# A change to a kernel

A Trainium2 kernel in Tile. Each change is traced through the code before it is run; then its result is given, and at the end why.

## The kernel

This version passes the check below. Parts that the changes do not touch are left out, as marked.

~~~python
from contextlib import ExitStack
import concourse.bass as bass
import concourse.tile as tile
from concourse import mybir
from concourse.masks import make_identity
from concourse._compat import with_exitstack
FP = mybir.dt.float32
FR = mybir.dt.float32r
AF = mybir.ActivationFunctionType
ALU = mybir.AluOpType
AX = mybir.AxisListType
PSUM = bass.MemoryType.PSUM
DRAM = bass.MemoryType.DRAM
P = 128
D = 512
NC = 4
T = 64
LK = 1601
LP = 1602
NKV = 8
G = 4
NT = 13
TAIL = LK - 12 * P
BLK = [(0, 384), (384, 384), (768, 384), (1152, 450)]
LB = 3
DIN = 1024
NCH = 8
NST = 16
HO = 1360
H8 = 170
NDN = 11
ISC = 128.0 ** -0.5
LAST_STAGE = 6
PINNED = ("vector", "scalar", "gpsimd")
WOB = 3
KVB, OB, MB = 4, 1, 1
VB, SB = 16, 11
VPLAN = ((), (0,), (1, 2), (3,), (4, 5), (6,), (7,), (8,), (9, 10), (11,), (12,), ())
KPLAN = (1, 2, None, 3, None, 0)
CPLAN = (0, 1, 2, None, None, 3)
AVPLAN = ((), (), (0, 1, 2, 3), (4, 5, 6, 7), (8, 9, 10, 11), (12,))
EXPLAN = ((0,), (1, 2), (3,), (4, 5), (6,), ())
BUFS = {"a2": 5, "lv": 3, "bc": 1, "xpad": 1, "b2": 5, "b4": 2, "w2": 3, "xr": 2}
BUFS_TAIL = {"a2": 6, "du": 2, "bc": 2, "xpad": 4, "s4": 11, "kb": 3, "b2": 8, "b4": 3, "w2": 12, "xr": 2}
def rows_of(t):
    return TAIL if t == 12 else P
class Late:
    def __init__(self, kernel, eng):
        self.kernel, self.tc, self.eng = kernel, kernel.tc, eng
    def __getattr__(self, name):
        f = getattr(self.eng, name)
        if not self.kernel.pinning:
            return f
        return lambda *a, **k: self.tc.keep_in_program_order(f(*a, **k))
class Side:
    def __init__(self, kernel, engines):
        self.nc = kernel.tc.nc
        self.late = {e: Late(kernel, getattr(self.nc, e)) for e in engines}
    def __getattr__(self, name):
        return self.late.get(name) or getattr(self.nc, name)
class Kernel:
    def __init__(self, ctx, tc, ins, out):
        self.ctx, self.tc, self.nc = ctx, tc, tc.nc
        self.i = ins
        self.out = out
        self.B = ins["x"].shape[0] // T
        self.n = 0
        self.pinning = True
        self.flush = False
    def nm(self, s):
        self.n += 1
        return f"{s}_{self.n}"
    def sb(self, tag, shape, dt=FP, bufs=None, pool=None):
        if pool is None:
            pool, bufs = self.ca if tag in MAMBA_TAGS else self.cp, bufs or self.bufs.get(tag)
            if tag in REST and self.tp and not self.tail:
                pool, bufs, tag = self.tp, REST[tag], tag + "_r"
        return pool.tile(shape, dt, name=self.nm(tag), tag=tag, bufs=bufs)
    def split(self, hi, lo, src, bias=None, eng=None):
        nc = self.nc
        eng = eng or nc.vector
        if bias is None:
            nc.scalar.copy(hi, src)
            eng.tensor_tensor(lo, src, hi.bitcast(FP), ALU.subtract)
        else:
            nc.scalar.activation(hi, src, AF.Identity, bias=bias)
            eng.scalar_tensor_tensor(lo, src, bias, hi.bitcast(FP), ALU.add, ALU.subtract)
    def rsqrt(self, out, v, eps, scale, pool, shape, big=None):
        nc = self.nc
        big = shape[1] > 1 if big is None else big
        w = self.sb("a2" if big else "rsq_w", shape, pool=None if big else pool)
        t = self.sb("a2" if big else "rsq_t", shape, pool=None if big else pool)
        eps = eps[: shape[0]]
        nc.scalar.activation(w, v, AF.Ln, bias=eps, scale=scale)
        nc.scalar.activation(w, w, AF.Exp, scale=-0.5)
        if big:
            nc.vector.tensor_scalar(t, v, scale, eps, ALU.mult, ALU.add)
            nc.vector.tensor_tensor(t, t, w, ALU.mult)
        else:
            nc.vector.scalar_tensor_tensor(t, v, eps, w, ALU.add, ALU.mult)
        nc.vector.scalar_tensor_tensor(t, t, -0.5, w, ALU.mult, ALU.mult)
        nc.vector.scalar_tensor_tensor(out, t, 1.5, w, ALU.add, ALU.mult)
    def recip(self, out, w):
        nc = self.nc
        nc.scalar.activation(out, w, AF.Ln)
        nc.scalar.activation(out, out, AF.Exp, scale=-1.0)
        nc.vector.tensor_tensor(w, w, out, ALU.mult)
        nc.vector.scalar_tensor_tensor(out, w, 2.0, out, ALU.subtract, ALU.mult, reverse0=True)
    def layernorm(self, out, x, n, pool):
        nc = self.nc
        st = self.sb("ln_st", [P, 6], pool=pool)
        mv = self.sb("ln_mv", [P, 2], pool=pool)
        rs = self.sb("ln_rs", [P, 1], pool=pool)
        nc.vector.bn_stats(st[:n], x)
        nc.vector.bn_aggr(mv[:n], st[:n])
        self.rsqrt(rs[:n], mv[:n, 1:2], self.eps5, 1.0, pool, [n, 1])
        nc.vector.tensor_scalar(out, x, mv[:n, 0:1], rs[:n], ALU.subtract, ALU.mult)
    def consts(self):
        nc, i = self.nc, self.i
        c = self.ctx.enter_context(self.tc.tile_pool(name="const", bufs=1))
        self.c = c
        self.ident = c.tile([P, P], FP, name="ident")
        make_identity(nc, self.ident)
        self.eps5 = c.tile([P, 1], FP, name="eps5")
        nc.gpsimd.memset(self.eps5, 1e-5)
        self.ones = c.tile([P, P], FP, name="ones")
        nc.gpsimd.memset(self.ones, 1.0)
        self.eps6 = c.tile([P, 1], FP, name="eps6")
        nc.gpsimd.memset(self.eps6, 1e-6)
        def ld(name, shape):
            t = c.tile(shape, FP, name="c_" + name)
            nc.sync.dma_start(out=t, in_=i[name])
            return t
        self.bq = ld("bq", [P, 32])
        self.bk = ld("bk", [P, NKV])
        self.bv = ld("bv", [P, NKV])
    def consts2(self):
        nc, i = self.nc, self.i
        c = self.c
        def ld(name, shape):
            t = c.tile(shape, FP, name="c_" + name)
            nc.sync.dma_start(out=t, in_=i[name])
            return t
        self.cw = ld("conv_w", [P, NCH, 4])
        self.cb = ld("conv_b", [P, NCH])
        self.bdt = ld("b_dt", [P, NCH])
        self.A = ld("A_log", [P, NCH, NST])
        self.Dp = ld("Dp", [P, NCH])
# ... lines 149 to 157 left out
    def scratch(self):
        d = self.ctx.enter_context(self.tc.tile_pool(name="scr", bufs=1, space=DRAM))
        self.d = d
        def t(name, shape):
            return d.tile(shape, FP, name="d_" + name)
        B = self.B
# ... lines 164 to 172 left out
        self.dn_s = [t(f"dn{c}", [P, D]) for c in range(NDN)]
        self.bc_s = [t(f"bc{g}", [32, P]) for g in range(B // 2)]
    def q_ln(self, p):
        nc, i = self.nc, self.i
        self.qp = p
        NQ = self.B * T
        self.qT = p.tile([P, 2, NC, NQ], FR, name="q_lnT", bufs=1)
# ... lines 180 to 203 left out
    def q_split(self, src, w, h=None):
        nc, p = self.nc, self.qp
        t = self.sb("q_w", [P, NC, w], pool=p, bufs=2)
        nc.sync.dma_start(out=t, in_=src)
        h = h or self.sb("q_wh", [P, 2, NC, w], FR, pool=p, bufs=2)
        self.split(h[:, 0], h[:, 1], t)
        return h
    def q_head(self, kv):
        nc, i, p = self.nc, self.i, self.qp
        NQ = self.B * T
        first = kv == 0
        wk = self.sb("wk", [P, 2, NC, P], FR, pool=self.xp, bufs=1) if first else None
        wk = self.q_split(i["Wk"][kv], P, wk)
# ... lines 217 to 245 left out
                wv = self.sb("wv", [P, 2, NC, 256], FR, pool=self.xp, bufs=1) if first else None
# ... lines 247 to 250 left out
    def x_ctx(self, b, k):
        nc = self.nc
        o, w = BLK[k]
        if k == LB:
            t = self.sb("cxt", [P, 2, NC, BLK[LB][1]], FR, pool=self.xp, bufs=1)
        else:
            t = self.sb("cxb", [P, 2, NC, BLK[0][1]], FR, pool=self.xp, bufs=3)
        for c in range(NC):
            st = self.sb("cst", [P, BLK[LB][1]], pool=self.xp, bufs=3)
            nc.sync.dma_start(out=st[:, :w], in_=self.i["ctxT"][b, c, :, o : o + w])
            self.split(t[:, 0, c, :], t[:, 1, c, :], st[:, :w], eng=nc.gpsimd)
        self.ctxb[(b, k)] = t
    def cblk(self, b, k):
        if (b, k) not in self.ctxb:
            self.x_ctx(b, k)
        return self.ctxb[(b, k)]
    def at(self, t):
        blk = min(t // 3, LB)
        return blk, (t - 3 * blk) * P
    def x_v(self, b, j, t):
        nc = self.nc
        if j not in self.wv_t:
            w = self.sb("wv", [P, 2, NC, 256], FR, pool=self.xp, bufs=1)
# ... lines 274 to 276 left out
        ps = self.px.tile([P, D], FP, name=self.nm("v_ps"), tag="kv", bufs=KVB)[:, :256]
# ... lines 278 to 288 left out
    def x_w(self, b, i):
        if (b, i) == (0, 0):
            self.wkt[(b, i)] = self.kpre[0]
            return
        w = self.sb("wk", [P, 2, NC, P], FR, pool=self.xp, bufs=1)
        self.nc.sync.dma_start(out=w.bitcast(FP), in_=self.wk_s[i])
        self.wkt[(b, i)] = w
    def x_q(self, b, i):
        q = self.sb("q", [P, 2, 256], FR, pool=self.xp, bufs=2)
        self.nc.sync.dma_start(out=q.bitcast(FP), in_=self.q_s[i][b].rearrange("p l g t -> p l (g t)"))
        self.q[(b, i)] = q
    def x_k(self, b, i, blk, w):
# ... lines 301 to 303 left out
        ps = self.px.tile([P, D], FP, name=self.nm("k_ps"), tag="kv", bufs=KVB)
# ... lines 305 to 312 left out
    def x_s(self, b, i, st):
        nc = self.nc
        q = self.q[(b, i)]
        S = self.S.setdefault((b, i), [])
# ... lines 317 to 319 left out
        for g in [(2 * st, 2 * st + 1)] + ([(12,)] if st == 5 else []):
            sp = self.px.tile([P, 2, 256], FP, name=self.nm("s_ps"), tag="kv", bufs=KVB)
# ... lines 322 to 338 left out
    def x_max(self, b, i):
        nc = self.nc
        m = self.mf.pop((b, i))
        ps = self.px.tile([P, 2, 256], FP, name=self.nm("m_ps"), tag="m", bufs=MB)
        for h in range(2):
            nc.tensor.transpose(ps[:, 0, h * P : (h + 1) * P], m[:, 0, h * P : (h + 1) * P], self.ident)
        col = self.sb("mc", [P, 2], pool=self.xp, bufs=2)
        nc.vector.tensor_reduce(col, ps[:, 0].rearrange("p (h k) -> p h k", k=P), AX.X, ALU.max, negate=True)
        self.mm[(b, i)] = (ps, col)
    def x_spread(self, b, i):
        ps, col = self.mm[(b, i)]
        for h in range(2):
            self.nc.tensor.matmul(
                ps[:, 1, h * P : (h + 1) * P], lhsT=col[:, h : h + 1].to_broadcast([P, P]), rhs=self.ident, start=True, stop=True
            )
    def x_exp(self, b, i, n):
        nc = self.nc
        ps = self.mm[(b, i)][0]
        S = self.S[(b, i)]
# ... lines 358 to 388 left out
    def x_av(self, b, i, ts):
        nc = self.nc
        if ts[0] == 0:
            self.o[(b, i)] = self.px.tile([P, 2, 256], FP, name=self.nm("o_ps"), tag="o", bufs=OB)
        ps = self.o[(b, i)]
        j, hc = i // 2, (i % 2) * P
        S = self.S[(b, i)]
        for t in ts:
            r = rows_of(t)
            nc.tensor.matmul(ps[:, 0], lhsT=self.v[(b, j, t)][:r, hc : hc + P], rhs=S[t // 2][:r, t % 2], start=t == 0, stop=t == NT - 1)
# ... lines 399 to 415 left out
            ot = self.sb("ot", [P, 1, G, 2, T], pool=self.xp, bufs=OTB)
            nc.scalar.activation(ot[:, 0, :, odd], oav, AF.Identity, bias=self.bv[:, i : i + 1])
        else:
            ot = self.sb("ot", [P, 2, G, 2, T], FR, pool=self.xp, bufs=OTB)
# ... lines 420 to 425 left out
    def x_wo(self, b, i):
        nc = self.nc
        if i == 0:
            x = self.xw.tile([P, D], FP, name=self.nm("x1"), tag="x1")
# ... lines 430 to 435 left out
        ot = self.ot.pop((b, i))
        ps = self.px.tile([P, D], FP, name=self.nm("w_ps"), tag="kv", bufs=KVB)
# ... lines 438 to 463 left out
        def k(u, blk):
            if u and (*u, blk) not in self.kt:
                self.kt[(*u, blk)] = self.x_k(*u, blk, self.wkt[u])
                return 2.13
            return 0
# ... lines 469 to 522 left out
    def total(self, src, tag):
        nc = self.nc
        n = src.shape[1]
        ps = self.acc()
        nc.tensor.matmul(ps[:, :n], lhsT=self.ones, rhs=src, start=True, stop=True)
        t = self.sb(tag, [P, n])
        nc.vector.tensor_copy(t, ps[:, :n])
        return t
    def prep(self):
        nc, i = self.nc, self.i
        self.consts2()
        def hilo(src, dst):
            w = self.sb("b2", [P, D])
            nc.sync.dma_start(out=w, in_=src)
            t = self.sb("b4", [P, 2, D], FR)
            self.split(t[:, 0], t[:, 1], w, eng=nc.gpsimd)
            nc.sync.dma_start(out=dst, in_=t.bitcast(FP))
# ... lines 540 to 544 left out
        for c in range(NC):
            w = self.sb("b2", [P, D])
            nc.sync.dma_start(out=w, in_=i["ffnT"][c])
            pos = self.sb("b2", [P, D])
            nc.vector.tensor_scalar(pos, w, 0.5, None, ALU.is_gt)
            nt = self.sb("b2", [P, D])
            nc.vector.scalar_tensor_tensor(nt, w, -0.5, pos, ALU.is_lt, ALU.subtract)
            t = self.sb("b4", [P, 2, D], FR)
            nc.scalar.activation(t[:, 0], nt, AF.Copy, scale=-1.0)
            nc.sync.dma_start(out=self.ffn_s[c], in_=t[:, 0].bitcast(FP))
            m = self.sb("b2", [P, D])
            nc.vector.tensor_tensor(m, t[:, 0].bitcast(FP), w, ALU.mult)
            nc.vector.tensor_reduce(acc[:, 0, c : c + 1], m, AX.X, ALU.add)
# ... lines 558 to 562 left out
        self.s_ffn = self.c.tile([P, 1], FP, name="s_ffn")
# ... lines 564 to 576 left out
        for m, name in enumerate(("w_gate", "w_up", "w_down")):
            for hf in range(2):
                w = self.sb("b2", [P, D])
                nc.sync.dma_start(out=w[:, :340], in_=i[name][:, hf * 340 : (hf + 1) * 340])
                r = self.sb("po_r", [P, 2])
# ... lines 582 to 586 left out
        self.oct = self.c.tile([P, 3], FP, name="s_oct")
        self.othr = self.c.tile([P, 2, 3], FP, name="s_othr")
# ... lines 589 to 593 left out
        def tern(m, src, sgn, dst, w, ko):
            wt = self.sb("b2", [P, D])
            nc.sync.dma_start(out=wt[:, :w], in_=src)
            pos = self.sb("b2", [P, D])
            nc.vector.tensor_scalar(pos[:, :w], wt[:, :w], self.othr[:, 0, m : m + 1], None, ALU.is_gt)
            nc.vector.scalar_tensor_tensor(pos[:, :w], wt[:, :w], self.othr[:, 1, m : m + 1], pos[:, :w], ALU.is_lt, ALU.subtract)
            t = self.sb("b2", [P, D], FR)
            o = ko[1]
            nk = w // o
# ... lines 603 to 618 left out
        for k in range(NKV):
            for g in range(G):
                hilo(i["Wo"][k * G + g], self.wo_s[k][:, g])
                yield 1.5
    def lnT(self, x, n, hl=True, tg="b2"):
        ln = self.sb(tg, [P, D])
        self.layernorm(ln, x, P, self.cp)
        return self.trT(ln, n, hl, tg)
    def trT(self, ln, n, hl=True, tg="b2"):
        nc = self.nc
        tp = self.acc().rearrange("p (c t) -> p c t", t=P)
        for c in range(NC):
            nc.tensor.transpose(tp[:, c, :], ln[:, c * P : (c + 1) * P], self.ident)
        if hl:
            r = self.sb("b4", [P, 2, NC, P], FR)
            self.split(r[:, 0], r[:, 1], tp)
            return lambda c, a: r[:, a, c, :]
        r = self.sb(tg, [P, NC, P], FP)
        nc.scalar.copy(r, tp)
        return lambda c, a: r[:, c, :]
    def acc(self):
        return self.pc.tile([P, D], FP, name=self.nm("acc"), tag="acc", bufs=self.accb)
    def silu(self, x, e, r):
        nc = self.nc
        nc.scalar.activation(e, x, AF.Exp, scale=-1.0)
        nc.vector.tensor_scalar(e, e, 1.0, 1e38, ALU.add, ALU.min)
        self.recip(r, e)
        nc.vector.tensor_tensor(x, x, r, ALU.mult)
    def lin(self, lt, wts, N=D, exact=False, tg="w2"):
        ps = self.acc()[:, :N]
        for c, w in enumerate(wts):
            self.mm3(ps, lambda a: lt(c, a), w, N, c == 0, c == len(wts) - 1, exact, tg)
        return ps
    def mm32(self, ps, x, wt, start, stop):
        w = self.sb("w2", [P, D])
        self.nc.sync.dma_start(out=w, in_=wt)
        self.nc.tensor.matmul(ps, lhsT=x, rhs=w, start=start, stop=stop)
    def mm3(self, ps, lhsT, wt, N, start, stop, exact=False, tg="w2"):
        nc = self.nc
        if exact:
# ... lines 659 to 672 left out
    def chain(self, gi, bs):
# ... lines 674 to 677 left out
        def ffn(x, xo):
            fb = self.sb("b2", [P, D])
            nc.sync.dma_start(out=fb, in_=i["ffn_b"])
            nc.gpsimd.tensor_tensor(fb, fb, x, ALU.add)
            ps = self.lin(self.lnT(x, n), self.ffn_s, exact=True)
            yield 6
            nc.vector.scalar_tensor_tensor(xo, ps, self.s_ffn, fb, ALU.mult, ALU.add)
            yield 3
# ... lines 686 to 688 left out
            lambda x, xo: self.xattn1(bs, x, xo),
            self.attn1,
            self.ffn1,
        ]
        for f in blocks[: LAST_STAGE - 1]:
            xo = self.sb("xr", [P, D])
            yield from f(x, xo)
            x = xo
        nc.sync.dma_start(out=self.out[r0 : r0 + n, :], in_=x)
    def mamba(self, gi, x, xo):
        nc, i = self.nc, self.i
        tail = self.tail
        lt = self.lnT(x, P, hl=False, tg="a2")
        u = self.sb(self.tv, [P, NCH, 2, T])
        gs = 2 if tail else 4
        def proj(m):
            w = self.sb(self.tw, [P, NC, P])
            nc.sync.dma_start(out=w, in_=i["W_inT"][m])
            ps = self.acc()
            for k in range(NC):
                nc.tensor.matmul(ps[:, :P], lhsT=w[:, k, :], rhs=lt(k, 0), start=k == 0, stop=k == NC - 1)
            return ps[:, :P].rearrange("p (b t) -> p b t", t=T)
        def gate(c, z):
            nc.scalar.copy(z[:, c % 4], proj(NCH + c))
            if c % gs == gs - 1:
                self.silu(z[:, c % 4 - gs + 1 : c % 4 + 1], self.sb("a2", [P, gs, 2, T]), self.sb("a2", [P, gs, 2, T]))
        for c in range(NCH):
            psv = proj(c)
            xp = self.sb("xpad", [P, 2, T + 3])
            nc.gpsimd.memset(xp[:, :, 0:3], 0.0)
            nc.scalar.copy(xp[:, :, 3:], psv)
            uc = u[:, c]
            nc.scalar.activation(uc, xp[:, :, 0:T], AF.Identity, bias=self.cb[:, c : c + 1], scale=self.cw[:, c, 0:1])
            if not tail:
                yield 1
            for t in range(1, 4):
                nc.vector.scalar_tensor_tensor(uc, xp[:, :, t : t + T], self.cw[:, c, t : t + 1], uc, ALU.mult, ALU.add)
            yield 2 if tail else 1
            if c % gs == gs - 1:
                self.silu(u[:, c - gs + 1 : c + 1], self.sb("a2", [P, gs, 2, T]), self.sb("a2", [P, gs, 2, T]))
                yield gs
        wx = self.sb(self.tw, [P, NCH, 64])
        nc.sync.dma_start(out=wx, in_=i["W_xT"])
        ps = self.acc()
        for c in range(NCH):
            nc.tensor.matmul(ps[:64, :P], lhsT=wx[:, c, :], rhs=u[:, c].rearrange("p b t -> p (b t)"), start=c == 0, stop=c == NCH - 1)
        sm = self.sb("sm", [64, P], bufs=1)
        nc.scalar.copy(sm, ps[:64, :P])
        sq = self.sb("a2", [64, P])
        nc.vector.tensor_tensor(sq, sm, sm, ALU.mult)
        ps2 = self.acc()
        nc.tensor.matmul(ps2[:64, :P], lhsT=self.rblk, rhs=sq, start=True, stop=True)
        rs = self.sb("a2", [64, P])
        self.rsqrt(rs, ps2[:64, :P], self.eps6, self.rmean, self.cp, [64, P])
        nc.vector.tensor_tensor(sm, sm, rs, ALU.mult)
        nc.sync.dma_start(out=self.bc_s[gi], in_=sm[32:64])
        yield 3
        if tail:
            z = self.sb(self.tv, [P, NCH, 2, T])
            for c in range(NCH):
                gate(c, z[:, c // 4 * 4 : c // 4 * 4 + 4])
                yield 1.5
        dt = self.sb(self.tv, [P, NCH, 2, T])
        for h in range(2):
            ps = self.acc()
            wdt = self.sb(self.tw, [32, D])
            nc.sync.dma_start(out=wdt, in_=i["W_dtT"][:, h * D : (h + 1) * D])
            for c in range(4):
                cs = slice(c * P, (c + 1) * P)
                nc.tensor.matmul(ps[:, cs], lhsT=wdt[:, cs], rhs=sm[:32], start=True, stop=True)
            for c in range(4):
                k = 4 * h + c
                nc.scalar.activation(dt[:, k], ps[:, c * P : (c + 1) * P].rearrange("p (b t) -> p b t", t=T), AF.Identity, bias=self.bdt[:, k : k + 1])
                if c % gs == gs - 1:
                    self.softplus(dt[:, k - gs + 1 : k + 1], [P, gs, 2, T], nc.vector if tail and k < SPV else nc.gpsimd)
                    yield gs * 2
        HS = self.hs
        nh = NST // HS
        dus = None if tail else self.sb(self.tv, [P, NCH, 2, T])
        def bcast(sh):
            bc = self.sb("bc", [P, 2, HS, 2, T])
            for a in range(2):
                r = a * NST + sh * HS
                nc.sync.dma_start(
                    out=bc[:, a].rearrange("p s b t -> p (s b t)"),
                    in_=self.bc_s[gi][r : r + HS].rearrange("r t -> (r t)")[None, :].to_broadcast([P, HS * P]),
                )
            return bc
        def scan(c, sh, bc):
            da = self.sb(self.td, [P, HS, 2, T])
            for s in range(HS):
                k = sh * HS + s
                nc.scalar.activation(da[:, s], dt[:, c], AF.Exp, scale=self.A[:, c, k : k + 1])
            nc.gpsimd.memset(da[:, :, :, 0:1], 0.0)
            du = dus[:, c]
            if sh == 0:
                nc.gpsimd.tensor_tensor(du, dt[:, c], u[:, c], ALU.mult)
            h = self.sb(self.ts, [P, HS, 2, T])
            nc.gpsimd.tensor_tensor(h, bc[:, 0], du[:, None].to_broadcast([P, HS, 2, T]), ALU.mult)
            yield 1
            hf, df = h.rearrange("p s b t -> p (s b t)"), da.rearrange("p s b t -> p (s b t)")
            nc.vector.tensor_tensor_scan(hf, df, hf, 0.0, ALU.mult, ALU.add)
            yield 1
            (nc.gpsimd if c % 2 else nc.vector).tensor_tensor(h, h, bc[:, 1], ALU.mult)
            yield 1
            y = da[:, 0]
            nc.vector.tensor_reduce(y.rearrange("p b t -> p (b t)"), h.rearrange("p s b t -> p (b t) s"), AX.X, ALU.add)
            nc.vector.scalar_tensor_tensor(u[:, c], u[:, c], self.Dp[:, c : c + 1] if sh == 0 else 1.0, y, ALU.mult, ALU.add)
            yield 1
        wps = None
        if tail:
            CS = 4
            bcs = [bcast(sh) for sh in range(nh)]
            das = [self.acc().rearrange("p (s b t) -> p s b t", s=CS, b=2) for _ in range(2)]
            for da in das:
                nc.scalar.activation(da[:, :, :, 0:1], self.ident[:, : 2 * CS].rearrange("p (s b o) -> p s b o", s=CS, o=1), AF.Copy, scale=0.0)
            hp = self.acc()
            yp = [self.acc() for _ in range(2)]
            wps = self.acc()
            def finish(c):
                uc = u[:, c]
                y = yp[c % 2][:, :P].rearrange("p (b t) -> p b t", t=T)
                nc.vector.scalar_tensor_tensor(uc, uc, self.Dp[:, c : c + 1], y, ALU.mult, ALU.add)
                nc.gpsimd.tensor_tensor(uc, uc, z[:, c], ALU.mult)
                self.mamba_out(c, uc, wps)
            for c in range(NCH):
                du = self.sb("du", [P, 2, T])
                nc.gpsimd.tensor_tensor(du, dt[:, c], u[:, c], ALU.mult)
                for k0 in range(0, NST, CS):
                    da = das[k0 // CS % 2]
                    for s in range(CS):
                        nc.scalar.activation(da[:, s, :, 1:], dt[:, c, :, 1:], AF.Exp, scale=self.A[:, c, k0 + s : k0 + s + 1])
                    bc, o = bcs[k0 // HS], k0 % HS
                    if o == 0:
                        h8 = self.sb(self.ts, [P, HS, 2, T])
                    h = h8[:, o : o + CS]
                    hf = h.rearrange("p s b t -> p (s b t)")
                    (nc.vector if c < HV else nc.gpsimd).tensor_tensor(h, bc[:, 0, o : o + CS], du[:, None].to_broadcast([P, CS, 2, T]), ALU.mult)
                    eng, hs = (nc.gpsimd, hf) if k0 == CS else (nc.vector, hp)
                    nc.vector.tensor_tensor_scan(hs, da.rearrange("p s b t -> p (s b t)"), hf, 0.0, ALU.mult, ALU.add)
                    eng.tensor_tensor(hf, hs, bc[:, 1, o : o + CS].rearrange("p s b t -> p (s b t)"), ALU.mult)
                    for s in range(CS):
                        nc.tensor.matmul(
                            yp[c % 2][:, :P], lhsT=self.ident, rhs=h[:, s].rearrange("p b t -> p (b t)"), start=k0 + s == 0, stop=k0 + s == NST - 1
                        )
                    if c and k0 == CS:
                        finish(c - 1)
                    yield 15 / 4
            finish(NCH - 1)
        else:
            for sh in range(nh):
                bc = bcast(sh)
                for c in range(NCH):
                    yield from scan(c, sh, bc)
            wps = self.acc()
            for c in range(NCH):
                if c % 4 == 0:
                    z = self.sb("a2", [P, 4, 2, T])
                gate(c, z)
                yield 0.8
                if c % 4 == 3:
                    uc = u[:, c - 3 : c + 1]
                    nc.vector.tensor_tensor(uc, uc, z, ALU.mult)
                    for k in range(c - 3, c + 1):
                        self.mamba_out(k, u[:, k], wps)
                        yield 1
        nc.vector.tensor_tensor(xo, wps, x, ALU.add)
    def mamba_out(self, c, uc, ps):
        yt = self.sb("a2", [P, 2, P], FR)
        self.split(yt[:, 0, :], yt[:, 1, :], uc.rearrange("p b t -> p (b t)"))
        self.mm3(ps, lambda a: yt[:, a, :], self.wout_s[c], D, c == 0, c == NCH - 1, tg=self.t4)
    def softplus(self, x, shape, eng):
        nc = self.nc
        z = self.sb("a2", shape)
        w = self.sb("a2", shape)
        l = self.sb("a2", shape)
        q = self.sb("a2", shape) if self.tail else w
        nc.scalar.activation(z, x, AF.Abs)
        nc.scalar.activation(z, z, AF.Exp, scale=-1.0)
        nc.vector.tensor_scalar(w, z, 1.0, None, ALU.add)
        nc.scalar.activation(l, w, AF.Ln)
        nc.vector.scalar_tensor_tensor(w, w, -1.0, z, ALU.add, ALU.subtract)
        nc.vector.tensor_tensor(l, l, w, ALU.subtract)
        eng.tensor_scalar(q, z, 1.0 / 3.0, -0.5, ALU.mult, ALU.add)
        eng.tensor_tensor(q, q, z, ALU.mult)
        eng.tensor_scalar(q, q, 1.0, None, ALU.add)
        eng.tensor_tensor(q, q, z, ALU.mult)
        nc.vector.tensor_tensor(q, q, l, ALU.subtract)
        nc.vector.scalar_tensor_tensor(q, z, 2e-3, q, ALU.is_lt, ALU.mult)
        nc.vector.tensor_tensor(l, l, q, ALU.add)
        nc.vector.scalar_tensor_tensor(x, x, 0.0, l, ALU.max, ALU.add)
    def xattn1(self, bs, x, xo):
        nc, i = self.nc, self.i
        lt = self.lnT(x, P, hl=False)
        GW = [(0, (256, 256)), (1, (256, 256)), (2, (192, 192)), (2, (194,))]
        SW = [512, 512, 577]
        TS = ((0, 4), (4, 8), (8, NT))
        def scores(k, b):
            q0 = k * T
            if self.tail:
                s = self.sb("bc", [T, LP])
                S = [s[:, :512], s[:, 512:1024], s[:, 1024:]]
            else:
                S = [self.sb("b2", [T, 512]), self.sb("b2", [T, 512]), self.sb("b2", [T, 578])]
            o = 0
            for m, ws in GW:
                ps = self.acc()
                e = 0
                for w in ws:
                    cx = self.sb(self.tc4, [P, NC, 256])
                    nc.sync.dma_start(out=cx[:, :, :w], in_=i["ctxT"][b, :, :, o + e : o + e + w].rearrange("c p k -> p c k"))
                    for c in range(2):
# ... lines 901 to 909 left out
                    if self.tail:
                        yield 2
                lo = self.sb("b2", [T, D])
                nc.scalar.copy(lo[:, :e], ps[T:, :e])
                so = o - 512 * m
# ... lines 915 to 923 left out
            for m in range(3):
                nc.scalar.activation(S[m][:, : SW[m]], S[m][:, : SW[m]], AF.Exp, bias=nm[:, 3:4], accum_out=sm2[:, m : m + 1])
            sm = sm2[:, 3:4]
            nc.vector.tensor_reduce(sm, sm2[:, 0:3], AX.X, ALU.add)
            nc.vector.reciprocal(sm, sm)
            yield 3
            return S, sm
        def values(k, b, S, sm):
            q0 = k * T
            pts = []
            for m, (t0, t1) in enumerate(TS):
                pt = self.sb("b2", [P, 5, T])
                tp = self.acc().rearrange("p (t q) -> p t q", q=T)
                for t in range(t0, t1):
# ... lines 938 to 946 left out
            for t in range(0, NT, 2):
                two = t + 1 < NT
                r = rows_of(t)
                cx = self.sb(self.tc4, [P, 2, D])
                if two:
                    nc.sync.dma_start(out=cx, in_=i["ctxN"][b, t * P : (t + 2) * P, :].rearrange("(u p) d -> p u d", p=P))
# ... lines 953 to 961 left out
            if not self.tail:
                yield NT
            ta = self.sb("b2", [T, D])
            nc.scalar.copy(ta, ps[T:])
            nc.vector.tensor_tensor(ta, ps[:T], ta, ALU.add)
            if q0 == 0:
                nc.vector.scalar_tensor_tensor(xo[:T], ta, sm, x[:T], ALU.mult, ALU.add)
            else:
                tb = self.sb("b2", [P, D])
                nc.scalar.activation(tb[q0 : q0 + T], ta, AF.Copy, scale=sm)
                nc.vector.tensor_tensor(xo[q0 : q0 + T], tb[q0 : q0 + T], x[q0 : q0 + T], ALU.add)
            yield 2
# ... lines 974 to 979 left out
        else:
            for k, b in enumerate(bs):
                S, sm = yield from scores(k, b)
                yield from values(k, b, S, sm)
    def attn1(self, x, xo):
        nc = self.nc
# ... lines 986 to 988 left out
        def proj(m):
            if not tail:
                return self.lin(lt, self.wat_s[m], tg=self.t4)
            ps = self.acc()
            for c in range(NC):
                self.mm32(ps, lt(c, 0), w32[m, c], c == 0, c == NC - 1)
            return ps
        tr = []
        for m in (1, 0):
            ps = proj(m)
            t1 = self.sb("b2", [P, D])
            nc.scalar.activation(t1, ps, AF.Copy, scale=self.rot[:, 0:1])
            r = self.sb("b2", [P, D])
            psv = ps.rearrange("p (d two) -> p d two", two=2)
            tv = t1.rearrange("p (d two) -> p d two", two=2)
            rv = r.rearrange("p (d two) -> p d two", two=2)
            nc.vector.scalar_tensor_tensor(rv[:, :, 0], psv[:, :, 1], self.rot[:, 1:2], tv[:, :, 0], ALU.mult, ALU.add)
            nc.vector.scalar_tensor_tensor(rv[:, :, 1], psv[:, :, 0], self.rot[:, 2:3], tv[:, :, 1], ALU.mult, ALU.add)
            tp = self.acc().rearrange("p (c t) -> p c t", t=P)
            for c in range(NC):
                nc.tensor.transpose(tp[:, c, :], r[:, c * P : (c + 1) * P], self.ident)
            t = self.sb(self.tl, [P, NC, P])
            nc.scalar.copy(t, tp)
            tr.append(t)
            yield 4
        kT, qT = tr
        ps = proj(2)
        vb = self.sb("b4", [P, 16, 2, 32])
        nc.gpsimd.memset(vb, 0.0)
        for h2 in range(2):
# ... lines 1019 to 1023 left out
        yield 4
        ot = self.sb("b4", [P, 1, NC, P]) if tail else self.sb("b4", [P, 2, NC, P], FR)
        def scores(c):
            sp = self.acc()
            spv = sp.rearrange("p (h t) -> p h t", t=T)
            if self.tail:
                nc.tensor.matmul(spv, lhsT=self.ident, rhs=self.causal[:, None, :].to_broadcast([P, 8, T]), start=True, stop=False)
            kbs = [self.sb(self.tk, [P, 8, T]) for _ in range(2)]
            for k, kb in enumerate(kbs):
                (nc.vector if self.tail and c == 0 and k else nc.gpsimd).tensor_tensor(
                    kb, kT[:, c, k * T : (k + 1) * T][:, None, :].to_broadcast([P, 8, T]), self.hmask[:, :, None].to_broadcast([P, 8, T]), ALU.mult
                )
            for k, kb in enumerate(kbs):
# ... lines 1037 to 1042 left out
                )
            s = self.sb("b2", [P, 8, T])
            m = self.sb("a1m", [P, 8], bufs=4)
            if self.tail:
# ... lines 1047 to 1057 left out
        def values(c, s):
            tp = self.acc().rearrange("p (k q) -> p k q", q=P)
            sf = s.rearrange("p h t -> p (h t)")
            for k in range(NC):
                nc.tensor.transpose(tp[:, k, :], sf[:, k * P : (k + 1) * P], self.ident)
            pT = self.sb("b2", [P, NC, P])
            nc.scalar.copy(pT, tp)
            op = self.acc()
# ... lines 1066 to 1073 left out
        def wo(c):
            if tail:
                self.mm32(ps, ot[:, 0, c], w32[3, c], c == 0, c == NC - 1)
            else:
                self.mm3(ps, lambda a: ot[:, a, c], self.wat_s[3][c], D, c == 0, c == NC - 1, tg=self.t4)
        ahead = self.ahead
        ss = []
# ... lines 1081 to 1097 left out
    def ffn1(self, x, xo):
# ... lines 1099 to 1102 left out
        def lins(o, w):
# ... lines 1104 to 1112 left out
            for m in range(2):
                ps = pss[m] if self.tail else self.lin(lt, [g[:, m, o : o + w] for g in self.gu_s], N=w, exact=True)
                t = self.sb("b2", [P, D])
                nc.scalar.activation(t[:, :w], ps, AF.Copy, scale=self.oct[:, m : m + 1])
                gu.append(t)
                yield 2
            gus[o] = gu
        def act(o, w):
            e = self.sb("b2", [P, D])
            h = gus[o][0]
            self.silu(h[:, :w], e[:, :w], self.sb("b2", [P, D])[:, :w])
            nc.vector.tensor_tensor(h[:, :w], h[:, :w], gus[o][1][:, :w], ALU.mult)
            yield 3
        def down(o, w):
            h = gus[o][0]
            nk = (w + P - 1) // P
            if w % P:
                nc.gpsimd.memset(h[:, w : nk * P], 0.0)
            tp = self.acc().rearrange("p (c t) -> p c t", t=P)
            for c in range(nk):
                nc.tensor.transpose(tp[:, c, :], h[:, c * P : (c + 1) * P], self.ident)
            ht = self.sb("b4", [P, 2, NC, P], FR)
            self.split(ht[:, 0, :nk], ht[:, 1, :nk], tp[:, :nk])
            for c in range(nk):
                cc = o // P + c
                self.mm3(dn, lambda a: ht[:, a, c, :], self.dn_s[cc], D, cc == 0, cc == NDN - 1, True, self.tn)
            yield 4
        cols = ((0, 512), (512, 512), (1024, 336))
        steps = FFN_TAIL if self.tail else tuple((f, k) for k in range(3) for f in "lad")
        for f, k in steps:
            yield from {"l": lins, "a": act, "d": down}[f](*cols[k])
        nc.vector.scalar_tensor_tensor(xo, dn, self.oct[:, 2:3], x, ALU.mult, ALU.add)
    def setup(self, **env):
        self.__dict__.update(env)
    def run(self):
        nc, tc, ctx = self.nc, self.tc, self.ctx
        nc.scalar.preload_act_table_set("natural_log_exp_and_others")
        self.setup(bufs=BUFS, accb=2, hs=4, tail=False, ahead=1, **TAGS)
        self.pc = ctx.enter_context(tc.tile_pool(name="pc", bufs=2, space=PSUM))
        xctx = ctx.enter_context(ExitStack())
        self.px = xctx.enter_context(tc.tile_pool(name="px", bufs=2, space=PSUM))
        self.consts()
        self.scratch()
        self.xw = ctx.enter_context(tc.tile_pool(name="xw", bufs=2))
        self.xp = xctx.enter_context(tc.tile_pool(name="xp", bufs=2))
        qctx = ctx.enter_context(ExitStack())
        self.q_ln(qctx.enter_context(tc.tile_pool(name="qp", bufs=2, side="right")))
        B = self.B
        sizes = GROUPS.get(B) or [1] * B
        groups, k = [], 0
        for m in sizes:
            groups.append(list(range(k, k + m)))
            k += m
        self.place = {b: (k * T, len(g) * T) for g in groups for k, b in enumerate(g)}
        side, self.tp = [], None
        def start(gen, now, cost, end):
            env = {k: getattr(self, k) for k in ENV}
            if not self.tail:
                env["nc"] = Side(self, PINNED)
            side.append({"gen": gen, "cost": cost, "got": 0.0, "t0": now, "end": end, "env": env})
        def advance(now):
            base = {k: getattr(self, k, None) for k in ENV}
            for c in list(side):
                self.setup(**c["env"])
                goal = c["cost"] * min(1.0, (now - c["t0"]) / max(c["end"] - c["t0"], 1e-9))
                if now >= c["end"]:
                    goal = 1e9
                while c["got"] < goal:
                    try:
                        c["got"] += next(c["gen"])
                    except StopIteration:
                        if PRINT_COST:
                            print("side", c["got"])
                        side.remove(c)
                        break
            self.setup(**base)
        gi, now, xdone = 0, 0.0, 0.0
        for cost, fin in self.x_all(list(range(B))):
            xdone += cost
            if not self.flush:
                advance(xdone / X_COST)
            if fin == 0:
                qctx.close()
                self.cp = ctx.enter_context(tc.tile_pool(name="cp", bufs=2, side="right"))
                actx = ctx.enter_context(ExitStack())
                self.ca = actx.enter_context(tc.tile_pool(name="ca", bufs=2, side="right"))
                start(self.prep(), xdone / X_COST, PREP_COST, PREP_END)
            if fin is not None and gi < len(groups) and groups[gi][-1] == fin:
                g = groups[gi]
                now = xdone / X_COST
                last = gi == len(groups) - 1
                if last:
                    self.pinning = False
                    xctx.close()
                    actx.close()
                    self.pc = ctx.enter_context(tc.tile_pool(name="pt", bufs=3, space=PSUM))
                    self.ca = self.cp = self.tp = ctx.enter_context(tc.tile_pool(name="tp", bufs=2))
                    self.setup(bufs=BUFS_TAIL, accb=6, hs=8, tail=True, ahead=2, **TAGS_TAIL)
                start(self.chain(gi, g), now, CHAIN_COST, now + SPAN[gi])
                if last:
                    side.insert(0, side.pop())
                gi += 1
        while side:
            now += 0.01
            advance(now)
TAGS = {"tw": "a2", "ts": "a2", "td": "a2", "tc4": "b4", "tk": "b2", "t4": "w2", "tl": "b2", "tn": "w2", "tv": "lv"}
TAGS_TAIL = {"tw": "w2", "ts": "s4", "td": "s4", "tc4": "s4", "tk": "kb", "t4": "s4", "tl": "s4", "tn": "w2", "tv": "s4"}
ENV = ("nc", "cp", "ca", "pc", "bufs", "accb", "hs", "tail", "ahead", *TAGS)
GROUPS = {8: [2, 2, 2, 2], 2: [2]}
SPAN = [3.1,3.1,2.6,0.2]
PREP_END = 2.8
MAMBA_TAGS = ("a2", "lv", "bc", "xpad", "sm")
FFN_TAIL = (("l", 0), ("l", 1), ("a", 0), ("l", 2), ("a", 1), ("d", 0), ("a", 2), ("d", 1), ("d", 2))
REST = {"w2":8,"b4":3}
OTB = 1
SPV, HV = 2, 1
X_COST = 236.0
PREP_COST = 168.0
PRINT_COST = False
CHAIN_COST = 377.0
@with_exitstack
def perceiver_kernel(ctx: ExitStack, tc: tile.TileContext, ins, out: bass.AP):
    Kernel(ctx, tc, ins, out).run()
def _oct():
    import numpy as np
    triples = [(1, 2, 3), (1, 4, 5), (1, 7, 6), (2, 4, 6), (2, 5, 7), (3, 4, 7), (3, 6, 5)]
    J = np.zeros((8, 8), np.int64)
    S = np.zeros((8, 8), np.float32)
    def put(j, i, k, s):
        J[i, k], S[i, k] = j, s
    put(0, 0, 0, 1.0)
    for i in range(1, 8):
        put(0, i, i, 1.0)
        put(i, 0, i, 1.0)
        put(i, i, 0, -1.0)
    for a, b, c in triples:
        for x, y, z in ((a, b, c), (b, c, a), (c, a, b)):
            put(x, y, z, 1.0)
            put(y, x, z, -1.0)
    return J, S
def _layout(inp):
    import numpy as np
    f = np.float32
    B = inp["x"].shape[0]
    r = {}
    r["x"] = inp["x"].reshape(B * T, D)
    cx = inp["ctx_4096"]
    r["ctxN"] = cx
    ct = np.zeros((B, D, LP), f)
    ct[:, :, :LK] = np.transpose(cx, (0, 2, 1))
    r["ctxT"] = ct.reshape(B, NC, P, LP)
    r["Wq"] = inp["L0_xattn_Wq"].reshape(NC, P, NKV, D).transpose(2, 1, 0, 3)
    r["bq"] = inp["L0_xattn_bq"].reshape(32, P).T
    wkv = inp["L0_xattn_Wkv"].reshape(NC, P, 2 * NKV * P)
    r["Wk"] = wkv[:, :, : NKV * P].reshape(NC, P, NKV, P).transpose(2, 1, 0, 3)
    r["Wv"] = wkv[:, :, NKV * P :].reshape(NC, P, NKV // 2, 256).transpose(2, 1, 0, 3)
    r["bk"] = inp["L0_xattn_bkv"][: NKV * P].reshape(NKV, P).T
    r["bv"] = inp["L0_xattn_bkv"][NKV * P :].reshape(NKV, P).T
    r["Wo"] = inp["L0_xattn_Wo"].reshape(32, P, D)
    r["bo"] = np.broadcast_to(inp["L0_xattn_bo"][None], (P, D))
    r["W_inT"] = inp["L0_attn_W_in"].reshape(16, P, NC, P).transpose(0, 3, 2, 1)
    r["W_inN"] = inp["L0_attn_W_in"].T.reshape(NC, P, 2 * DIN)
    r["conv_w"] = inp["L0_attn_conv_w"].reshape(NCH, P, 4).transpose(1, 0, 2)
    r["conv_b"] = inp["L0_attn_conv_b"].reshape(NCH, P).T
    r["W_xT"] = inp["L0_attn_W_x"].reshape(64, NCH, P).transpose(2, 1, 0)
    r["W_dtT"] = inp["L0_attn_W_dt"].T
    r["b_dt"] = inp["L0_attn_b_dt"].reshape(NCH, P).T
    r["A_log"] = inp["L0_attn_A_log"].reshape(NCH, P, NST).transpose(1, 0, 2)
    r["Dp"] = inp["L0_attn_D"].reshape(NCH, P).T
    r["W_outT"] = inp["L0_attn_W_out"].T.reshape(NCH, P, D)
    r["ffnT"] = inp["L0_ffn_weight"].T.reshape(NC, P, D)
    r["ffn_b"] = np.broadcast_to(inp["L0_ffn_bias"][None], (P, D))
    r["attnT"] = np.stack([inp["L1_attn_" + w].T.reshape(NC, P, D) for w in ("wq", "wk", "wv", "wo")])
    J, S = _oct()
    for name, key in (("gateM", "w_gate"), ("upM", "w_up")):
        w = inp["L1_ffn_" + key][J]
        r[name] = w.transpose(0, 3, 1, 2).reshape(NC, P, HO)
        r[key] = inp["L1_ffn_" + key].reshape(P, 680)
    w = inp["L1_ffn_w_down"][J].transpose(0, 3, 1, 2).reshape(HO, D)
    dn = np.zeros((NDN * P, D), f)
    dn[:HO] = w
    r["downM"] = dn.reshape(NDN, P, D)
    r["w_down"] = inp["L1_ffn_w_down"].reshape(P, 680)
    rows = np.arange(D) // 64
    r["sgn_in"] = (-S[rows]).reshape(NC, P, 8).transpose(1, 0, 2)
    sd = np.zeros((NDN * P, 8), f)
    sd[:HO] = -S[np.arange(HO) // H8]
    r["sgn_dn"] = sd.reshape(NDN, P, 8).transpose(1, 0, 2)
    t = np.tile(np.arange(T, dtype=f), 2)
    r["rot"] = np.stack([np.cos(t), -np.sin(t), np.sin(t)], axis=1).astype(f)
    q = np.tile(np.arange(T), 2)[:, None]
    r["causal"] = np.where(np.arange(T)[None] <= q, 0.0, -1e30).astype(f)
    r["hmask"] = (np.arange(P)[:, None] // 16 == np.arange(8)[None]).astype(f)
    grp = np.array([0] * 32 + [1] * 16 + [2] * 16)
    r["rblk"] = (grp[:, None] == grp[None]).astype(f)
    r["rmean"] = (1.0 / np.array([32.0] * 32 + [16.0] * 32))[:, None].astype(f)
    return {k: np.ascontiguousarray(v) for k, v in r.items()}
def kernel(**inputs):
    import numpy as _np
    import concourse.bacc as _bacc
    import concourse.tile as _tile
    from concourse import mybir as _mybir
    from concourse.bass_utils import run_bass_kernel_spmd as _run
    nc = _bacc.Bacc("TRN2", target_bir_lowering=False, num_devices=1)
    arrays, ins = {}, {}
    for name, a in _layout({k: _np.asarray(v) for k, v in inputs.items()}).items():
        arrays[f"in_{name}_dram"] = a
        ins[name] = nc.dram_tensor(f"in_{name}_dram", a.shape, _mybir.dt.from_np(a.dtype), kind="ExternalInput").ap()
    B = inputs["x"].shape[0]
    out = nc.dram_tensor("out_0_dram", (B * T, D), _mybir.dt.from_np(_np.dtype("float32")), kind="ExternalOutput").ap()
    with _tile.TileContext(nc, schedule_with_timeline_sim=True) as tc:
        perceiver_kernel(tc, ins, out)
    r = _run(nc, [arrays], core_ids=[0])
    return r.results[0]["out_0_dram"].reshape(B, T, D)
~~~

## The check

Each version is built for the chip and then run in the instruction-level simulator with its race detector on. The run must end, and the outputs must be finite and agree with the reference within bounds. A version can fail by a data race, a semaphore race, a deadlock, NaN or inf, wrong values, a read of memory that it has not written, or a refusal by the build. The simulator fills memory that was never written with NaN and refuses most reads of bytes that still belong to an earlier tile. Tile gives a tile its slot at its first write; tiles of one tag take their slots in the order in which the code first writes them, while other ready work may be reordered; a deadlock over slots is found when the kernel is built.

## Change 1, to the kernel above

~~~diff
--- before.py
+++ after.py
@@ -40,7 +40,7 @@
 CPLAN = (0, 1, 2, None, None, 3)
 AVPLAN = ((), (), (0, 1, 2, 3), (4, 5, 6, 7), (8, 9, 10, 11), (12,))
 EXPLAN = ((0,), (1, 2), (3,), (4, 5), (6,), ())
-BUFS = {"a2": 5, "lv": 3, "bc": 1, "xpad": 1, "b2": 5, "b4": 2, "w2": 3, "xr": 2}
+BUFS = {"d": 2, "a2": 3, "y": 2, "lv": 3, "bc": 1, "xpad": 1, "b2": 5, "b4": 2, "w2": 3, "xr": 2}
 BUFS_TAIL = {"a2": 6, "du": 2, "bc": 2, "xpad": 4, "s4": 11, "kb": 3, "b2": 8, "b4": 3, "w2": 12, "xr": 2}
 def rows_of(t):
     return TAIL if t == 12 else P
@@ -791,7 +791,7 @@
             yield 1
             (nc.gpsimd if c % 2 else nc.vector).tensor_tensor(h, h, bc[:, 1], ALU.mult)
             yield 1
-            y = da[:, 0]
+            y = self.sb("y", [P, 2, T])
             nc.vector.tensor_reduce(y.rearrange("p b t -> p (b t)"), h.rearrange("p s b t -> p (b t) s"), AX.X, ALU.add)
             nc.vector.scalar_tensor_tensor(u[:, c], u[:, c], self.Dp[:, c : c + 1] if sh == 0 else 1.0, y, ALU.mult, ALU.add)
             yield 1
@@ -1215,13 +1215,13 @@
         while side:
             now += 0.01
             advance(now)
-TAGS = {"tw": "a2", "ts": "a2", "td": "a2", "tc4": "b4", "tk": "b2", "t4": "w2", "tl": "b2", "tn": "w2", "tv": "lv"}
+TAGS = {"tw": "a2", "ts": "a2", "td": "d", "tc4": "b4", "tk": "b2", "t4": "w2", "tl": "b2", "tn": "w2", "tv": "lv"}
 TAGS_TAIL = {"tw": "w2", "ts": "s4", "td": "s4", "tc4": "s4", "tk": "kb", "t4": "s4", "tl": "s4", "tn": "w2", "tv": "s4"}
 ENV = ("nc", "cp", "ca", "pc", "bufs", "accb", "hs", "tail", "ahead", *TAGS)
 GROUPS = {8: [2, 2, 2, 2], 2: [2]}
 SPAN = [3.1,3.1,2.6,0.2]
 PREP_END = 2.8
-MAMBA_TAGS = ("a2", "lv", "bc", "xpad", "sm")
+MAMBA_TAGS = ("d", "a2", "y", "lv", "bc", "xpad", "sm")
 FFN_TAIL = (("l", 0), ("l", 1), ("a", 0), ("l", 2), ("a", 1), ("d", 0), ("a", 2), ("d", 1), ("d", 2))
 REST = {"w2":8,"b4":3}
 OTB = 1
~~~

### Trace

1. Hunks in order.
 - `BUFS`: `a2` goes from 5 to 3 slots. New tags are `d` with 2 and `y` with 2. `BUFS_TAIL` is unchanged.
 - `scan`: `y` becomes its own tile `[P, 2, T]`, no longer the view `da[:, 0]`.
 - `TAGS`: `td` goes from `a2` to `d`, so only `da` in the non-tail `scan` leaves `a2`. `ts` and `tw` stay in `a2`.
 - `MAMBA_TAGS`: gains `d` and `y`, so `sb` takes both from `self.ca`.

2. Space. An `a2` slot is 2048 bytes: `[P, D]`, `[P, NC, P]` and `[P, HS, 2, T]` with HS 4 are all 512 fp32. Before, 5 x 2048 = 10240 bytes. After, 3 x 2048 + 2 x 2048 + 2 x 512 = 11264 bytes. Growth is 1 KiB per partition. The whole total cannot be formed from the printed lines, so no finding rests on it.

3. The `y` tile. `tensor_reduce(y..., h..., AX.X, ALU.add)` writes all of `[P, 2, T]`, and the next `scalar_tensor_tensor` reads it on the same engine. Operands are fp32 in SBUF. The writer comes first under the same name, and Tile orders the pair because it tracks the tile's accesses. Slots rotate between two, each free after that read. This closes.

4. The `d` tile. `da` is written by four `activation` calls, its first columns are cleared by `memset`, and the scan reads it. With `y` gone from it, its last reader is `tensor_tensor_scan`. Trips c=0, 1, 2 take slots 0, 1, 0; the third waits only for the first scan. No cycle there.

5. Who else holds `a2` in a non-tail `mamba`? `lt = self.lnT(x, P, hl=False, tg="a2")` writes `ln`, then `r`. `ln` is freed by the transposes. `r` is read through `lt(k, 0)` in every `proj`, and in the non-tail branch `gate(c, z)` calls `proj(NCH + c)` only after all scans. So `r` holds one slot for nearly the whole function, leaving two of three.

6. First convolution trips. `proj(0)` takes `w`, freed after four matmuls. At c=3, `silu` takes two `a2` tiles: `e`, then its reciprocal. With `r` that makes three, which fits. c=7 is the same, once the earlier weights are freed.

7. The next use is the normalization. `sq` is first written by `tensor_tensor(sq, sm, sm, ALU.mult)` and freed by the `ps2` matmul. `rs = self.sb("a2", [64, P])` is only named here. `rsqrt` receives shape `[64, P]`, so `big` is true, and both `w` and `t` are taken with `pool=None` under tag `a2`, hence from `self.ca`. First writes in order: `sq`, `w` (Ln), `t` (`tensor_scalar`), then `rs` (last line).

8. Can `rs` get a slot? Its first write is `nc.vector.scalar_tensor_tensor(out, t, 1.5, w, ALU.add, ALU.mult)`. That instruction reads `t` and `w`, so neither can be released before it completes. Live at that point: `r`, `w`, `t`. That is all three. Before the change, with five slots, `r`, `sq`, `w`, `t`, `rs` fit exactly.

9. Could `r` leave earlier? Its last reader is the matmul of `proj(15)`. That needs a weight tile `w` of tag `tw`, which is `a2`, first written after `rs` in code order. It also comes after the `a2` tiles of the earlier gates. So `rs` waits for `r`, and `r` waits for tiles that come behind `rs`. Reordering of other ready work does not help, since first writes within a tag keep code order. The cycle closes.

10. Does this branch run? `BUFS` and `TAGS` serve every group but the last. `SPAN` has four entries and `GROUPS[8]` gives four groups, so the first three are non-tail for B = 8. The reference's B is not printed; B = 2 would have only the tail group. `chain`'s block list is partly left out, though `mamba` takes, after `gi`, the `x` and `xo` its loop passes.

11. Other places. Non-tail `softplus` holds `z`, `w` and `l` at once, with `r` making four. The gate needs `z`, `e` and the reciprocal beside `r` for c=3, also four. Both exceed three and would be stuck as well, later in the order.

12. Weighing. The new tiles `d` and `y` are sound, and their space is small. The reduced `a2` count leaves `rsqrt` needing a fourth slot under a tile held until the gates. That cycle holds on every schedule and is met at the first non-tail `mamba`. The forecast is a deadlock over slots, found when the kernel is built.

Verdict before the run: it deadlocks (chance of passing: 3 in 100).

### Result

The version deadlocked.

~~~text
DeadlockException: Deadlock detected!
Tile x1_3129_16925 (needed by I-16926, InstDMACopy from kernel.py::431) is waiting for a slot of tag 'x1' of pool 'xw' (bufs=2); all of that tag's slots are held by x1_1863_10266, x1_668_4125.
Tile w2_2061_11369 (needed by I-11371, InstDMACopy from kernel.py::668) is waiting for a slot of tag 'w2' of pool 'cp' (bufs=3); all of that tag's slots are held by w2_2050_11328, w2_2051_11329, w2_2060_11368.
Tile a2_1364_7529 (needed by I-7537, InstTensorScalarPtr from kernel.py::54) is waiting for a slot of tag 'a2' of pool 'ca' (bufs=3); all of that tag's slots are held by a2_1232_6854, a2_1365_7530, a2_1366_7531.
Tile b2_1468_8082 (needed by I-8083, InstDMACopy from kernel.py::536) is waiting for a slot of tag 'b2' of pool 'cp' (bufs=5); all of that tag's slots are held by b2_1395_7684, b2_1424_7862, b2_1436_7920, b2_1450_7989, b2_1457_8022.
Tile cxb_2222_12173 (needed by I-12176, InstTensorCopy from kernel.py::83) is waiting for a slot of tag 'cxb' of pool 'xp' (bufs=3); all of that tag's slots are held by cxb_1657_9097, cxb_1674_9174, cxb_1686_9242.
Tile cst_2226_12186 (needed by I-12187, InstDMACopy from kernel.py::260) is waiting for a slot of tag 'cst' of pool 'xp' (bufs=3); all of that tag's slots are held by cst_2223_12174, cst_2224_12178, cst_2225_12182.
Tile wv_1986_10966 (needed by I-10967, InstDMACopy from kernel.py::274) is waiting for a slot of tag 'wv' of pool 'xp' (bufs=1); all of that tag's slots are held by wv_1858_10232.
Tile ot_1911_10544 (needed by I-10547, InstDMACopy from kernel.py::422) is waiting for a slot of tag 'ot' of pool 'xp' (bufs=1); all of that tag's slots are held by ot_1844_10164.
Tile wk_1955_10806 (needed by I-10807, InstDMACopy from kernel.py::294) is waiting for a slot of tag 'wk' of pool 'xp' (bufs=1); all of that tag's slots are held by wk_1889_10417.
[cut]
~~~

## Trying a fix

Steps 7 to 9: `a2_1364_7529`, waiting at I-7537, is `rs`; `a2_1232_6854`, `a2_1365_7530` and `a2_1366_7531` are `r`, `w`, `t`. The cut message's other waits likely follow. `a2` needs four slots, also for step 11; one comes from `d`, whose single live `da` needs one.

~~~diff
--- before.py
+++ after.py
@@ -41,5 +41,5 @@
 AVPLAN = ((), (), (0, 1, 2, 3), (4, 5, 6, 7), (8, 9, 10, 11), (12,))
 EXPLAN = ((0,), (1, 2), (3,), (4, 5), (6,), ())
-BUFS = {"d": 2, "a2": 3, "y": 2, "lv": 3, "bc": 1, "xpad": 1, "b2": 5, "b4": 2, "w2": 3, "xr": 2}
+BUFS = {"d": 1, "a2": 4, "y": 2, "lv": 3, "bc": 1, "xpad": 1, "b2": 5, "b4": 2, "w2": 3, "xr": 2}
 BUFS_TAIL = {"a2": 6, "du": 2, "bc": 2, "xpad": 4, "s4": 11, "kb": 3, "b2": 8, "b4": 3, "w2": 12, "xr": 2}
 def rows_of(t):
~~~

In code order at most four `a2` tiles live at once: `sq` leaves after the `ps2` matmul, so `rs` takes its slot, and `softplus` and the gate also peak at four. One `d` slot suffices, since each `da` ends at its scan. The three tags stay at 11264 bytes, still 1 KiB above the passing kernel. The remaining risks are that space and a left-out use of `a2`; both look small. Chance of passing: 85 in 100.

The patched version passed the check.

The pass confirms that four `a2` slots suffice and that 11264 bytes for the three tags fit; it was not run on a chip. The patch cures the fault for the check. It gives up the second `d` slot: the next `da` waits for the previous scan. The separate `d` and `y` stay. Which freed slot `rs` takes, that of `sq` or another, is not shown; the count of four does not depend on it. The two counts changed together: a slot fewer for `d` frees none of `a2`, so the fourth `a2` slot ended the wait, and the run does not show whether `d` had to go to 1. The forecast's count did not cover the left-out lines.

## Why change 1 failed

The given Tile rule decides: first writes of a tag keep code order, so a tile that is read until later first writes of its own tag keeps its slot while the earlier ones wait. The live ranges come from the code. Before the change five slots stood against a peak of four, in `rsqrt` as in `softplus` and the gate; the change left three, one too few.

On a chip. The build stops while the instructions are being ordered, so no program exists and nothing reaches a chip.

The trace in hindsight. Steps 7 to 9 decided it, and they hold where `rs` waits.

Step 8 is false in "fit exactly" for `r`, `sq`, `w`, `t`, `rs`: `w` is computed from `ps2`, whose matmul is the last reader of `sq`, so `sq` has had its last read before `w` is written. Four are live, and five slots leave one spare. Step 7 is false in "The next use is the normalization": `wx = self.sb(self.tw, [P, NCH, 64])` is an `a2` tile first written before `sq`, but its matmuls free it before `w` is written, so the count at `rs` stays.

The result settles step 10's doubt about B: a non-tail group does run. Step 11's later shortages, in `softplus` and in the gate, each recount to four tiles; the failing build did not get that far, and the patched version has the four slots they need.

To carry over. When a change lowers the slot count of a shared tag, count every tile of that tag live at each point where a new one is first written, including long-lived tiles such as a layer's normalized input and tiles a helper takes itself. Moving one user to another tag pays for a slot only where that user was live at the peak; here `da` is not live at the point where `rs` waits.
